# A change to a kernel

A Trainium2 kernel in raw Bass. Each change is traced through the code before it is run; then its result is given, and at the end why.

## The inputs

The reference program's inputs, by name, type and shape:

~~~text
x: float32 [1354, 256]
adj: float32 [1354, 1354]
L0_gnn_Wq: float32 [256, 256]
L0_gnn_bq: float32 [256]
L0_gnn_Wk: float32 [256, 256]
L0_gnn_bk: float32 [256]
L0_gnn_Wv: float32 [256, 256]
L0_gnn_bv: float32 [256]
L1_gnn_W_sa: float32 [256, 256]
L1_gnn_a_sa: float32 [1, 512]
L1_gnn_W_gcnb: float32 [256, 256]
L1_gnn_b_gcnb: float32 [256]
L1_gnn_Wa: float32 [1, 512]
L1_gnn_ba: float32 [1]
L1_gnn_Wb: float32 [1, 512]
L1_gnn_bb: float32 [1]
L2_gnn_W: float32 [256, 256]
L2_gnn_b: float32 [256]
L3_gnn_W: float32 [256, 256]
L3_gnn_U: float32 [256, 256]
~~~

## The kernel

This version passes the check below. Parts that the changes do not touch are left out, as marked.

~~~python
from contextlib import ExitStack
import concourse.bass as bass
from concourse import mybir
ALU = mybir.AluOpType
ACT = mybir.ActivationFunctionType
AX_X = mybir.AxisListType.X
F32 = mybir.dt.float32
F32R = mybir.dt.float32r
BF16 = mybir.dt.bfloat16
P = 128
N = 1354
D = 256
C = D // P
NB = -(-N // P)
LAST = N - (NB - 1) * P
W = D + 2
WA = D + 4
BANK = 512
PER = BANK // P
NG = -(-NB // PER)
NT = NG * NB
CW = [min(BANK, N - g * BANK) for g in range(NG)]
# ... lines 23 to 25 left out
RING = 3
# ... lines 27 to 32 left out
def rows(b):
    return LAST if b == NB - 1 else P
def blocks(g):
    return range(g * PER, min((g + 1) * PER, NB))
def last_of(g):
    return blocks(g)[-1] + 1
# ... lines 39 to 42 left out
        self.scores, self.shifts, self.moved, self.values, self.sums = scores, shifts, moved, values, sums
B0 = Banks([0, 1], [2, 3], [3, 7], [6, 5], [4, 5, 6, 7])
B3 = Banks([4, 5], [6, 7], [6, 7], [1, 2], [0, 1, 2, 3])
TURNED = [[2, 4, 1, 0] + [2, 4] * 3 + [2], [3, 3, 7, 3, 7, 3, 7, 3, 3, 3, 3], [7, 3] * 4 + [7, 6, 7], [3, 4] * 4 + [3, 0, 3]]
XB_BANKS, XA_BANKS = [4, 5, 6, 7], [0, 1, 2, 3]
# ... lines 48 to 53 left out
def graph_layers_kernel(nc, x, adjT, wq, wk, wvT, wsa, wgcn, w2, w3, w3T, u3T, asa, cols, rws, eye, out):
    with ExitStack() as ctx:
        def sb(name, shape, dt=F32, home=ctx):
            return home.enter_context(nc.sbuf_tensor(name, shape, dt))
        def sem(name):
            return ctx.enter_context(nc.semaphore(name))
        def sems(name, n):
            return [sem(f"{name}{k}") for k in range(n)]
        def f(ap):
            return ap.bitcast(F32)
        x_sb = sb("x_sb", [P, NB, D])
        adjT_sb = sb("adjT_sb", [P, NB, N])
# ... lines 66 to 83 left out
        wb_hi, wb_lo = sb("wb_hi", [P, C, W], F32R), sb("wb_lo", [P, C, W], F32R)
        raw_a, raw_b = sb("raw_a", [P, C, WA]), sb("raw_b", [P, C, W])
        gram = sb("gram", [P, C, D])
        w3T_sb, u3T_sb = sb("w3T_sb", [P, C, D]), sb("u3T_sb", [P, C, D])
        rows_sb = sb("rows_sb", [P, 3 * D + 2])
# ... lines 89 to 98 left out
        r_all = sb("r_all", [P, NG * PER])
        mx = sb("mx", [P, 2, PER])
        mxr = sb("mxr", [P, 2, PER])
# ... lines 102 to 108 stand in the diff
        rs1 = sb("rs1", [P, NB])
        rsi = sb("rsi", [P, NB])
        sal = sb("sal", [P, NB])
        deg = sb("deg", [P, NB])
        rdeg = sb("rdeg", [P, NB])
        hT = [t[:, 0:C * N].rearrange("p (c n) -> p c n", c=C) for t in (big_hi, big_lo)]
        g = [t[:, :].rearrange("p (b w) -> p b w", w=W) for t in (big_hi, big_lo)]
        tT = [t[:, 0:C * N].rearrange("p (c n) -> p c n", c=C) for t in (mid_hi, mid_lo)]
        hb = [t[:, :].rearrange("p (b c n) -> p b c n", c=C, n=P) for t in (mid_hi, mid_lo)]
        at = [t[:, 0:RING * BANK].rearrange("p (r n) -> p r n", r=RING) for t in (mid_hi, mid_lo)]
        def staged(k):
            return s_sb[:, k, :].rearrange("p (c n) -> p c n", c=C)
        wq_sb, wk_sb = staged(11), staged(12)
        bq_rep = s_sb[:, 14, 0:C * P].rearrange("p (c n) -> p c n", c=C)
# ... lines 123 to 129 stand in the diff
        def slot3(n):
            k = n % SLOTS3
            return (s_sb[:, k, :] if k < SLOTS else more[:, k - SLOTS, :])[0:rows(n % NB), 0:CW[n // NB]]
        def sum1(n):
            return s_sb[0:rows(n % NB), 9 + n % 6, 0:CW[n // NB]]
        def ring(t, n):
            return t[0:rows(n % NB), n % RING, 0:CW[n // NB]]
# ... lines 137 to 142 stand in the diff
            if layer in (0, 3):
                return [t[:, :, b * P:b * P + rows(b)] for t in hT]
            return [t[:, b, :, 0:rows(b)] for t in hb]
        ps = ctx.enter_context(nc.psum_tensor("ps", [P, 8, BANK], F32))
# ... lines 147 to 150 left out
        cols_in, ident_in, w_in, wv_in, lw_in, row_in = (sem(n) for n in ("cols_in", "ident_in", "w_in", "wv_in", "lw_in",
                                                                          "row_in"))
        wsa_in, wg_in, w2_in, w3_in, asa_in = (sem(n) for n in ("wsa_in", "wg_in", "w2_in", "w3_in", "asa_in"))
        x_in, a_in = sems("x_in", NG), sems("a_in", 6)
        out_sent, pads_set, consts_set, prep_v = sem("out_sent"), sem("pads_set"), sem("consts_set"), sem("prep_v")
        gq_mm, rcol_mm, bcol_mm, uw_mm, gram_mm = (sem(n) for n in ("gq_mm", "rcol_mm", "bcol_mm", "uw_mm", "gram_mm"))
        rcol_set, bqk_set, uw_set, gram_set, wlr_set, wext_set = (
            sem(n) for n in ("rcol_set", "bqk_set", "uw_set", "gram_set", "wlr_set", "wext_set"))
        whi, wlo = sems("whi", 7), sems("wlo", 7)
        st, mv, veps, rstd, ln = (sem(n) for n in ("st", "mv", "veps", "rstd", "ln"))
        zd, zt, hhi, hlo = (sem(n) for n in ("zd", "zt", "hhi", "hlo"))
        x_add = sems("x_add", 4)
        t_mm, t_hi, t_lo = sems("t_mm", 2), sems("t_hi", 2), sems("t_lo", 2)
        v_mm, vhi, vlo = sems("v_mm", 2), sems("vhi", 2), sem("vlo")
        s_mm, s_add, s_max, s_sub = sems("s_mm", 2), sems("s_add", 2), sems("s_max", 2), sems("s_sub", 2)
        mt_mm, mx_red, mx_sum, mx_set, mb_mm = (sems("mt_mm", 2), sems("mx_red", 2), sem("mx_sum"), sems("mx_set", 2),
                                                sems("mb_mm", 2))
        phi, pf, plo, agg = sem("phi"), sems("pf", 2), sem("plo"), sems("agg", 2)
        bv_add, rinv_set = sem("bv_add"), sems("rinv_set", 2)
        idle_set = sem("idle_set")
# ... lines 171 to 177 stand in the diff
        zz_set, zz_max, t2_set, ez_set, al_set, ral_set, t2_scaled = (
            sem(n) for n in ("zz_set", "zz_max", "t2_set", "ez_set", "al_set", "ral_set", "t2_scaled"))
        rs_set, rsi_set, sal_set, joined, th_set = (sem(n) for n in ("rs_set", "rsi_set", "sal_set", "joined", "th_set"))
        p2_mm, biased, h2hi, h2lo, mask2, agg2 = (sem(n) for n in ("p2_mm", "biased", "h2hi", "h2lo", "mask2", "agg2"))
        eye_add, w_set, tot_add, tot_mm = sem("eye_add"), sem("w_set"), sem("tot_add"), sem("tot_mm")
        def wait(eng, s, value):
            if value > 0:
                eng.wait_ge(s, value)
# ... lines 186 to 191 left out
        def _(sp):
            def weight(dst, src, signal):
                sp.dma_start(dst, src.rearrange("(c p) n -> p c n", p=P)).then_inc(signal, 16)
            def x_part(b0, b1, signal):
                sp.dma_start(x_sb[:, b0:b1, :],
                             x[b0 * P:b1 * P, :].rearrange("(b p) d -> p b d", p=P)).then_inc(signal, 16)
            def adj_part(gi, j0, j1, signal):
                at_ = slice(gi * BANK, gi * BANK + CW[gi])
                sp.dma_start(adjT_sb[:, j0:j1, at_], adjT[:, j0:j1, at_]).then_inc(signal, 16)
# ... lines 201 to 209 left out
            sp.dma_start(x_sb[0:LAST, NB - 1, :], x[(NB - 1) * P:N, :]).then_inc(x_in[2], 16)
# ... lines 211 to 214 left out
            sp.dma_start(rows_sb[:, :], rws.partition_broadcast(P)).then_inc(row_in, 16)
# ... lines 216 to 227 left out
            for b in range(NB):
                sp.wait_ge(x_add[3], b + 1)
# ... lines 230 to 232 left out
        def _(pool):
# ... lines 234 to 237 left out
            def norm(layer, gi):
                b0, b1 = blocks(gi)[0], last_of(gi)
                pool.wait_ge(veps, NG * layer + gi + 1)
                pool.tensor_tensor(mr_all[:, b0:b1, 1], mr_all[:, b0:b1, 1], mhalf[:, 0:1].broadcast_to((P, b1 - b0)),
                                   ALU.pow).then_inc(rstd, 1)
                pool.wait_ge(rstd, NG * layer + gi + 1)
                pool.tensor_tensor(mr_all[:, b0:b1, 0], mr_all[:, b0:b1, 0], mr_all[:, b0:b1, 1],
                                   ALU.mult).then_inc(ln, 1)
            def add_bv(b):
                pool.wait_ge(zd, b + 1)
                pool.tensor_tensor(x_sb[0:rows(b), b, :], x_sb[0:rows(b), b, :], bv_row[0:rows(b), :],
                                   ALU.add).then_inc(bv_add, 1)
            for gi in range(NG):
                norm(0, gi)
            pool.wait_ge(row_in, 16)
            pool.tensor_scalar(bv_row, bv_row, 0.5, None, ALU.add).then_inc(half_add, 1)
            pool.wait_ge(half_add, 1)
            for b in range(NB):
                add_bv(b)
            norm(1, 0)
            norm(1, 1)
            def sides(gi):
# ... lines 260 to 273 stand in the diff
            adj_lo(1)
            adj_lo(3)
            adj_lo(5)
            adj_lo(7)
            sides(2)
            for k in range(LEAD, NT + LEAD):
                if k + 1 < NT and (k + 1) % 2:
# ... lines 281 to 285 left out
            def values2_lo(b):
                pool.wait_ge(h2hi, b + 1)
                pool.tensor_tensor(v_lo[0:rows(b), b, 0:D], vb[0:rows(b), b % 4, :], f(v_hi[0:rows(b), b, 0:D]),
                                   ALU.subtract).then_inc(h2lo, 1)
            def plus_eye(b):
                r, n = rows(b), (b // PER) * NB + b
                pool.wait_ge(mask2, n + 1)
                pool.tensor_tensor(adjT_sb[0:r, b, b * P:b * P + r], adjT_sb[0:r, b, b * P:b * P + r], ident[0:r, 0:r],
                                   ALU.add).then_inc(eye_add, 1)
# ... lines 295 to 308 left out
            def add_total(n):
                gi, j = n // NB, n % NB
                pool.wait_ge(w_set, n + 1)
                if j:
                    wait(pool, tot_add, 10 * gi + j - 1)
                    r = total[0:rows(j), gi % 2, 0:CW[gi]]
                    pool.tensor_tensor(r, r, slot3(n), ALU.add).then_inc(tot_add, 1)
# ... lines 316 to 318 left out
        def _(act):
            def split(k, dst, src, scale=1.0):
                act.activation(dst, src, ACT.Copy, scale=scale).then_inc(whi[k], 1)
            def z(b, layer):
                act.wait_ge(ln, NG * layer + b // PER + 1)
                wait(act, zt, NB * layer + b - 3)
                act.activation(z_buf[:, b % 4, :], x_sb[:, b, :], ACT.Identity, bias=mr_all[:, b, 0:1],
                               scale=mr_all[:, b, 1:2]).then_inc(zd, 1)
            def h_hi(b, layer):
                act.wait_ge(zt, NB * layer + b + 1)
                if layer == 1 and b == 0:
                    act.wait_ge(s_mm[0], NT)
                if layer == 2 and b == 0:
                    act.wait_ge(xb_mm, NT)
                act.activation(h_block(b, layer)[0], turned(b, layer)[:, :, 0:rows(b)], ACT.Relu).then_inc(hhi, 1)
            def t_hi_part(gi, a):
                for m, bank in enumerate((B3 if a else B0).moved):
                    dst = tT[0][:, m, gi * BANK:gi * BANK + CW[gi]]
                    act.wait_ge(t_mm[a], 2 * gi + m + 1)
                    if a:
                        act.activation(dst, ps[:, bank, 0:CW[gi]], ACT.Copy, scale=TINY).then_inc(t_hi[a], 1)
                    else:
                        act.activation(dst, ps[:, bank, 0:CW[gi]], ACT.Identity, bias=bqk[:, m:m + 1]).then_inc(t_hi[a], 1)
            def values(b, a):
# ... lines 343 to 345 left out
                act.activation(dst, ps[0:rows(b), bank, 0:D], ACT.Copy).then_inc(vhi[a], 1)
            def exps(n):
                act.wait_ge(s_sub[0], n + 1)
                wait(act, agg[0], n - 2)
                act.activation(ring(p_hi, n), slot(n), ACT.Exp, scale=2.0).then_inc(phi, 1)
                act.activation(slot(n), slot(n), ACT.Exp, scale=2.0).then_inc(pf[0], 1)
            def nonzero(k):
                wait(act, nz_sum, k)
                if k == 0:
                    act.wait_ge(wext_set, 1)
                    for part in a_in:
                        act.wait_ge(part, 16)
                act.activation(nz[0:rows(k), 0:N], adjT_sb[0:rows(k), k, :], ACT.Sign).then_inc(nz_set, 1)
            def degree(k):
                u = nz[0:rows(k), 0:N]
                act.wait_ge(nz_set, k + 1)
# ... lines 362 to 369 stand in the diff
                act.activation(sx[0:rows(b), b, :], ps[0:rows(b), bank, D:WA], ACT.Copy).then_inc(sx_set, 1)
                act.wait_ge(agg[0], 2 * NB + b + 1)
                act.activation(v_hi[0:rows(b), b, 0:D], ps[0:rows(b), bank, 0:D], ACT.Copy).then_inc(h1hi, 1)
            def lay_left(gi):
                act.wait_ge(left_mm, gi + 1)
                act.wait_ge(plo, 2 * SLOTS + gi + 1)
                bank = item_bank("left", gi)
                act.activation(left[:, gi, 0:CW[gi]], ps[:, bank, 0:CW[gi]], ACT.Copy).then_inc(left_set, 1)
                b0, b1 = blocks(gi)[0], last_of(gi)
                act.wait_ge(sx_set, b1)
                act.activation(e_left[:, b0:b1], sx[:, b0:b1, 1], ACT.Exp, scale=SLOPE).then_inc(el_set, 1)
# ... lines 381 to 398 left out
                    t_hi_part(1, 0)
                if s == 9:
                    t_hi_part(2, 0)
# ... lines 402 to 408 stand in the diff
                        nonzero((s - 13) // 2)
                if s == 14:
                    act.wait_ge(wext_set, 1)
                    act.wait_ge(wsa_in, 16)
                    act.wait_ge(t_mm[0], 2 * NG)
# ... lines 414 to 418 left out
                    split(3, wb_hi[:, :, :], raw_b[:, :, :])
                if 33 <= s < 37:
# ... lines 421 to 426 stand in the diff
                    z(s - 36, 1)
                    h1_hi(s - 40)
# ... lines 429 to 433 left out
                    lay_left(0)
            def adj_hi(n):
# ... lines 436 to 442 stand in the diff
                j = n % NB
                act.wait_ge(right_set, j // PER + 1)
# ... lines 445 to 450 stand in the diff
                act.activation(ez[:, b0:b1, :], zz[:, b0:b1, :], ACT.Exp, scale=-1.0).then_inc(ez_set, 1)
            def scale_b(gi):
                act.wait_ge(ral_set, gi + 1)
                for b in blocks(gi):
                    u, r = t2[0:rows(b), gi % 2, b % PER, :], rows(b)
                    act.wait_ge(t2_set, b + 1)
                    act.activation(u, u, ACT.Copy, scale=ral[0:r, b, 1:2]).then_inc(t2_scaled, 1)
            def tanh(gi):
                for b in blocks(gi):
                    u = t2[0:rows(b), gi % 2, b % PER, :]
# ... lines 461 to 490 left out
            lay_left(2)
            adj_hi(8)
# ... lines 493 to 498 stand in the diff
                    exp1(m + 2)
                for gi in range(NG):
                    if k == NB * gi + 12:
                        gates_exp(gi)
                    if k == NB * gi + 14:
# ... lines 504 to 509 stand in the diff
                    split(4, wa_hi[:, :, 0:D], raw_a[:, :, 0:D])
                if 27 <= k < 31:
# ... lines 512 to 516 left out
                if k == 36:
                    act.wait_ge(uw_mm, 1)
                    act.activation(gram[:, :, :], ps[:, 4, :].rearrange("p (c n) -> p c n", c=C),
                                   ACT.Copy).then_inc(uw_set, 1)
                if k == 39:
                    act.wait_ge(gram_mm, 1)
                    act.activation(gram[:, :, :], ps[:, 5, :].rearrange("p (c n) -> p c n", c=C),
                                   ACT.Copy).then_inc(gram_set, 1)
            def values2(b):
                act.wait_ge(biased, b + 1)
                act.wait_ge(xa_mm, NT)
                act.activation(v_hi[0:rows(b), b, 0:D], vb[0:rows(b), b % 4, :], ACT.Copy).then_inc(h2hi, 1)
# ... lines 529 to 588 left out
        def _(dve):
# ... lines 590 to 614 left out
            def t_lo_part(gi, a):
                for m, bank in enumerate((B3 if a else B0).moved):
# ... lines 617 to 622 left out
                    else:
                        dve.scalar_tensor_tensor(out=tT[1][:, m, at_], in0=ps[:, bank, 0:CW[gi]], scalar=bqk[:, m:m + 1],
                                                 in1=f(tT[0][:, m, at_]), op0=ALU.add, op1=ALU.subtract).then_inc(
                                                     t_lo[a], 1)
            def values_lo(b):
# ... lines 628 to 630 left out
                dve.tensor_tensor(v_lo[0:r, b, 0:D], ps[0:r, bank, 0:D], f(v_hi[0:r, b, 0:D]), ALU.subtract).then_inc(vlo, 1)
            def add(n):
                gi, j = n // NB, n % NB
                dve.wait_ge(a_in[(0 if j < 3 else 1 if j < 6 else 2 if j < 9 else 3) if gi == 0 else 3 + gi], 16)
                dve.wait_ge(s_mm[0], n + 1)
                wait(dve, plo, n - SLOTS + 1)
                if n == 11:
                    dve.wait_ge(bcol_mm, 1)
                dve.tensor_tensor(slot(n), ps[0:rows(j), B0.scores[n % 2], 0:CW[gi]], adj_tile(n),
                                  ALU.add).then_inc(s_add[0], 1)
            def top(gi, a, op):
# ... lines 642 to 647 left out
                if a == 0:
                    r = r_all[:, gi * PER:gi * PER + k]
                    dve.wait_ge(mx_red[0], gi + 1)
                    dve.tensor_tensor(mxr[:, gi % 2, 0:k], mxr[:, gi % 2, 0:k], r, ALU.add).then_inc(mx_sum, 1)
                    dve.wait_ge(mx_sum, gi + 1)
                    dve.tensor_tensor(mx[:, gi % 2, 0:k], mxr[:, gi % 2, 0:k], r, ALU.subtract).then_inc(mx_set[0], 1)
            def running(n, a, op):
# ... lines 655 to 658 left out
                m, mine = m_sb[0:rows(j), gi % 2, 0:CW[gi]], slot3 if a else slot
                if j == 1:
                    wait(dve, mt_mm[a], gi - 1)
# ... lines 662 to 665 left out
            def shift(n, a):
                gi, j = n // NB, n % NB
                bank, mine = (B3 if a else B0).shifts[gi % 2], slot3 if a else slot
                dve.wait_ge(mb_mm[a], gi + 1)
                dve.wait_ge(s_max[a], 10 * (gi + 1))
                dve.tensor_tensor(mine(n), mine(n), ps[0:rows(j), bank, 0:CW[gi]], ALU.subtract).then_inc(s_sub[a], 1)
            def weights_lo(n):
                dve.wait_ge(pf[0], n + 1)
                wait(dve, agg[0], n - 2)
                dve.tensor_tensor(ring(p_lo, n), slot(n), f(ring(p_hi, n)), ALU.subtract).then_inc(plo, 1)
# ... lines 676 to 693 stand in the diff
                dve.tensor_tensor(v_lo[0:r, b, 0:D], ps[0:r, bank, 0:D], f(v_hi[0:r, b, 0:D]),
                                  ALU.subtract).then_inc(h1lo, 1)
            dve.memset(m_sb[:, :, :], 0.0).then_inc(idle_set, 1)
            dve.memset(f(v_hi[:, :, D:D + 1]), 1.0)
            dve.memset(f(v_hi[:, :, D + 1:W]), 0.0)
            dve.memset(f(v_lo[:, :, D:W]), 0.0)
            dve.memset(raw_b[:, :, D + 1:W], 0.0)
            dve.memset(ones[:, :], 1.0)
            dve.memset(deg[:, :], 1.0)
            dve.memset(r_all[:, :], 0.0)
            dve.memset(sx[:, :, :], 0.0)
            dve.memset(zz[:, :, :], 0.0)
            dve.memset(rs1[:, :], 1.0)
            dve.wait_ge(cols_in, 16)
            for c in range(C):
                dve.tensor_copy(bq_rep[:, c, :], bq_col[:, c:c + 1].broadcast_to((P, P)))
            dve.tensor_copy(raw_a[:, :, D + 2:D + 3], cols_sb[:, 3, :].unsqueeze(2))
            dve.tensor_copy(raw_a[:, :, D + 3:WA], cols_sb[:, 5, :].unsqueeze(2)).then_inc(prep_v, 1)
            def first_stats(gi):
                dve.wait_ge(x_in[gi], 32 if gi == NG - 1 else 16)
# ... lines 714 to 719 left out
            for b in range(4):
                dve.tensor_scalar(z_buf[:, b, :], x_sb[:, b, :], mr_all[:, b, 1:2], mr_all[:, b, 0:1], ALU.mult,
                                  ALU.add).then_inc(zd, 1)
# ... lines 723 to 737 left out
            def weights1():
# ... lines 739 to 741 left out
                for c in range(C):
                    for s in range(2):
                        wait(dve, wlr_set, 2 * c + s)
# ... lines 745 to 760 left out
            def weights1_b():
                dve.wait_ge(wlo[1], 1)
                dve.tensor_copy(raw_b[:, :, D:D + 1], cols_sb[:, 2, :].unsqueeze(2))
                dve.tensor_copy(raw_b[:, :, D + 1:W], cols_sb[:, 4, :].unsqueeze(2)).then_inc(wext_set, 1)
            for s in range(NB, NT + LAG - 1):
# ... lines 766 to 793 left out
                if s == 38:
                    stats(7, 1)
                    for b in range(4, 8):
# ... lines 797 to 802 stand in the diff
                    h1_lo(s - 40)
                if 42 <= s < 46:
# ... lines 805 to 817 stand in the diff
                    dve.wait_ge(plo, NT)
                dve.tensor_scalar(sum1(n), adj_tile(n), 0.0, FAR, ALU.is_equal, ALU.mult).then_inc(masked, 1)
            def ramp(n):
                gi, j = n // NB, n % NB
                dve.wait_ge(masked, n + 1)
                dve.wait_ge(left_set, gi + 1)
                dve.wait_ge(sx_set, j + 1)
                dve.scalar_tensor_tensor(out=sum1(n), in0=left[0:rows(j), gi, 0:CW[gi]], scalar=sx[0:rows(j), j, 0:1],
                                         in1=sum1(n), op0=ALU.add, op1=ALU.max).then_inc(ramp_done, 1)
            def e_lo_part(n):
                dve.wait_ge(e_f, n + 1)
# ... lines 829 to 845 stand in the diff
                dve.wait_ge(ez_set, gi + 1)
                dve.tensor_scalar(ez[:, b0:b1, :], ez[:, b0:b1, :], 1.0, None, ALU.add).then_inc(al_set, 1)
                dve.wait_ge(al_set, gi + 1)
                dve.reciprocal(ral[:, b0:b1, :], ez[:, b0:b1, :]).then_inc(ral_set, 1)
            def join(gi):
# ... lines 851 to 860 stand in the diff
                dve.tensor_tensor(sal[:, b0:b1], ral[:, b0:b1, 0], rsi[:, b0:b1], ALU.mult).then_inc(sal_set, 1)
                dve.wait_ge(sal_set, gi + 1)
                for b in blocks(gi):
                    r, bank, u = rows(b), XA_BANKS[b % PER], t2[0:rows(b), gi % 2, b % PER, :]
                    dve.wait_ge(t2_scaled, b + 1)
                    dve.scalar_tensor_tensor(out=u, in0=ps[0:r, bank, 0:D], scalar=sal[0:r, b:b + 1], in1=u, op0=ALU.mult,
                                             op1=ALU.add).then_inc(joined, 1)
            def add_gated(gi):
                for b in blocks(gi):
                    r = rows(b)
                    dve.wait_ge(th_set, b + 1)
                    dve.scalar_tensor_tensor(out=x_sb[0:r, b, :], in0=t2[0:r, gi % 2, b % PER, :], scalar=0.5,
                                             in1=x_sb[0:r, b, :], op0=ALU.mult, op1=ALU.add).then_inc(x_add[1], 1)
            h1_lo(4)
            add_out(2)
            for b in blocks(2):
                stats(b, 1)
            for b in blocks(2):
# ... lines 879 to 903 left out
            for k in range(LEAD, NT + LEAD):
                m = k - LEAD
                for gi in range(NG):
# ... lines 907 to 910 left out
                if m + 1 < NT:
                    e_lo_part(m + 1)
                if m + 3 < NT:
                    mask(m + 3)
                    ramp(m + 3)
                if k + 1 < NT and (k + 1) % 2 == 0:
                    adj_lo(k + 1)
                for gi in range(NG):
                    if k == NB * gi + 13:
                        gates(gi)
                    if gi < 2 and k == NB * gi + 21:
                        add_gated(gi)
# ... lines 923 to 928 stand in the diff
                    h_lo(k - 36, 2)
            def bias2(b):
                r, bank = rows(b), P2_BANKS[b % 2]
                dve.wait_ge(p2_mm, b + 1)
                wait(dve, h2lo, b - 3)
                dve.tensor_tensor(vb[0:r, b % 4, :], ps[0:r, bank, 0:D], b2_row[0:r, :], ALU.add).then_inc(biased, 1)
            def mask_2(n):
                wait(dve, agg2, n - 5)
                dve.wait_ge(xa_mm, NT)
                dve.tensor_scalar(mask_tile(n), adj_tile(n), 0.0, None, ALU.not_equal).then_inc(mask2, 1)
            def out2(gi):
                dve.wait_ge(agg2, NB * (gi + 1))
                for b in blocks(gi):
                    r, bank = rows(b), G2_BANKS[gi][b % PER]
                    dve.wait_ge(rdeg_set, 1)
                    dve.scalar_tensor_tensor(out=x_sb[0:r, b, :], in0=ps[0:r, bank, 0:D], scalar=rdeg[0:r, b:b + 1],
                                             in1=x_sb[0:r, b, :], op0=ALU.mult, op1=ALU.add).then_inc(x_add[2], 1)
# ... lines 946 to 1046 left out
        def _(pe):
# ... lines 1048 to 1071 left out
            def values(b, a):
# ... lines 1073 to 1075 left out
                if a:
                    wait(pe, vhi[1], b - 1)
                else:
                    wait(pe, vlo, b - 1)
                n = D if a else W
                project(ps[0:rows(b), bank, 0:n], b, layer, (wb_hi, wb_lo), n).then_inc(v_mm[a], 1)
            def make_t(gi, a):
                layer = 3 if a else 0
                pe.wait_ge(hlo, NB * layer + last_of(gi))
                for m, bank in enumerate((B3 if a else B0).moved):
                    wait(pe, t_lo[a], 2 * (gi - 1) + m + 1)
# ... lines 1087 to 1092 left out
            def score(n, a):
                gi, j = n // NB, n % NB
                banks, layer = (B3, 3) if a else (B0, 0)
                pe.wait_ge(t_lo[a], 2 * gi + 2)
                pe.wait_ge(hlo, NB * layer + (max(j + 1, 8) if a else j + 1))
                wait(pe, s_add[a], n - 1)
# ... lines 1099 to 1103 left out
                ins.then_inc(s_mm[a], 1)
            def turn_max(gi, a):
                bank = (B3 if a else B0).shifts[gi % 2]
                pe.wait_ge(s_max[a], 10 * (gi + 1))
                if gi == 2:
                    pe.wait_ge(s_sub[a], NB)
                    if a:
                        pe.wait_ge(rinv_set[1], PER)
                for b in blocks(gi):
# ... lines 1113 to 1115 left out
            def spread_max(gi, a):
                bank = (B3 if a else B0).shifts[gi % 2]
                pe.wait_ge(mx_set[a], gi + 1)
                for b in blocks(gi):
                    k = b % PER
# ... lines 1121 to 1129 stand in the diff
                    mine = slice((b % PER) * P, (b % PER) * P + rows(b))
                    out_ap = ps[0:rows(b), banks[b % PER], 0:cols_]
                    pe.matmul(out_ap, left_[0][0:k, n % RING, mine], right_[0][0:k, j, 0:cols_], start=(j == 0), stop=False)
                    pe.matmul(out_ap, left_[0][0:k, n % RING, mine], right_[1][0:k, j, 0:cols_], start=False, stop=False)
                before_lo()
                for b in blocks(gi):
                    mine = slice((b % PER) * P, (b % PER) * P + rows(b))
                    ins = pe.matmul(ps[0:rows(b), banks[b % PER], 0:cols_], left_[1][0:k, n % RING, mine],
                                    right_[0][0:k, j, 0:cols_], start=False, stop=(j == NB - 1))
                return ins
            def aggregate0(n):
                gi = n // NB
                pe.wait_ge(phi, n + 1)
                if n == 0:
                    pe.wait_ge(hlo, NB)
                    pe.wait_ge(vlo, NB)
                    pe.wait_ge(t_lo[0], 2 * NG)
                weighted(n, B0.sums, (p_hi, p_lo), (v_hi, v_lo), W, lambda: pe.wait_ge(plo, n + 1),
                         x_add[0]).then_inc(agg[0], 1)
# ... lines 1149 to 1184 left out
            def item(kind, b):
# ... lines 1186 to 1192 left out
                else:
# ... lines 1194 to 1196 left out
                    elif kind_ == "h":
                        pe.wait_ge(h1lo, b_ + 1)
                        pe.wait_ge(sx_set, b_ + 1)
                    else:
                        pe.wait_ge(left_set, b_ + 1)
                return bank
            def project_g(b):
# ... lines 1204 to 1206 left out
                project(ps[0:rows(b), bank, 0:W], b, 1, (wb_hi, wb_lo), W).then_inc(g_mm, 1)
# ... lines 1208 to 1212 left out
            def lay_left(gi):
                bank = item("left", gi)
                pe.wait_ge(sx_set, last_of(gi))
# ... lines 1216 to 1218 left out
                ins.then_inc(left_mm, 1)
            for s in range(NB, NT + LAG):
# ... lines 1221 to 1231 left out
                if s == 37:
                    pe.wait_ge(x_add[0], 2 * PER)
# ... lines 1234 to 1245 left out
                if 45 <= s:
                    project_h(s - 41)
            def aggregate_b(n):
                gi = n // NB
                pe.wait_ge(ahi, n + 1)
                pe.wait_ge(glo, n % NB + 1)
                if n == 0:
# ... lines 1253 to 1259 stand in the diff
                pe.wait_ge(h1lo, n % NB + 1)
                if n == 0:
                    pe.wait_ge(left_set, NG)
                    pe.wait_ge(h1lo, NB)
                    pe.wait_ge(hlo, 2 * NB)
                weighted(n, XA_BANKS, (p_hi, p_lo), (v_hi, v_lo), W, lambda: pe.wait_ge(e_lo, n + 1),
# ... lines 1266 to 1268 left out
            aggregate_b(0)
            aggregate_b(1)
            turn(8, 1)
            aggregate_b(2)
            turn(9, 1)
            project_g(8)
            aggregate_b(3)
            turn(10, 1)
            project_g(9)
            aggregate_b(4)
            project_g(10)
            aggregate_b(5)
            project_h(8)
            project_h(9)
            aggregate_b(6)
            project_h(10)
# ... lines 1285 to 1293 stand in the diff
                    turn(0, 2)
                    turn(1, 2)
                if k == 37:
# ... lines 1297 to 1301 left out
                if k == 35:
                    pe.wait_ge(lw_in, 32)
                    pe.wait_ge(t2_set, NB)
# ... lines 1305 to 1308 left out
            def project2(b):
                pe.wait_ge(hlo, 2 * NB + b + 1)
                pe.wait_ge(wlo[4], 1)
                if b < 2:
                    pe.wait_ge(t2_set, NB)
# ... lines 1314 to 1317 left out
            def aggregate2(n):
# ... lines 1319 to 1327 left out
                if n == 2 * NB:
                    pe.wait_ge(x_add[2], PER)
# ... lines 1330 to 1364 left out
            def aggregate3(n):
# ... lines 1366 to 1371 left out
                if n % NB == 0:
                    wait(pe, x_add[3], last_of(gi - 1) if gi else 0)
# ... lines 1374 to 1386 left out
            for s in range(NT + LAG):
# ... lines 1388 to 1391 left out
                if s == 0:
                    pe.wait_ge(x_add[2], NB)
# ... lines 1394 to 1404 left out
                for gi in range(NG):
                    if s == NB * gi + 11:
                        if gi < 2:
                            pe.wait_ge(t_lo[1], 2 * NG)
# ... lines 1409 to 1413 left out
                for gi in range(NG):
# ... lines 1415 to 1417 left out
def kernel(**inputs):
    import numpy as _np
    import concourse.bacc as _bacc
    from concourse import mybir as _mybir
    from concourse.bass_utils import run_bass_kernel_spmd as _run
# ... lines 1423 to 1428 stand in the diff
        "wsa": a["L1_gnn_W_sa"], "wgcn": a["L1_gnn_W_gcnb"], "w2": a["L2_gnn_W"],
        "w3": a["L3_gnn_W"], "w3T": a["L3_gnn_W"].T, "u3T": a["L3_gnn_U"].T,
        "asa": a["L1_gnn_a_sa"].reshape(2, D),
# ... lines 1432 to 1442 left out
    args.append(nc.dram_tensor("out_dram", (N, D), _mybir.dt.float32, kind="ExternalOutput").ap())
# ... lines 1444 to 1446 left out
~~~

## The check

Each version is built for the chip and then run in the instruction-level simulator with its race detector on. The run must end, and the outputs must be finite and agree with the reference within bounds. A version can fail by a data race, a semaphore race, a deadlock, NaN or inf, wrong values, a read of memory that it has not written, or a refusal by the build. The simulator fills memory that was never written with NaN and refuses most reads of bytes that still belong to an earlier tile.

## Change 1, to the kernel above

~~~diff
--- before.py
+++ after.py
@@ -102,7 +102,6 @@
         rinv = sb("rinv", [P, NB])
         sx = sb("sx", [P, NB, 4])
         minus_r, e_left = sb("minus_r", [P, NB]), sb("e_left", [P, NB])
-        ext = sb("ext", [P, NB, 2])
         zz = sb("zz", [P, NB, 2])
         ez = sb("ez", [P, NB, 2])
         ral = sb("ral", [P, NB, 2])
@@ -123,7 +122,7 @@
         left = s_sb[:, 0:3, :]
         t2 = s_sb[:, 3:7, :].rearrange("p (u h) (b d) -> p u (h b) d", u=2, d=D)
         vb = m_sb[:, :, :].rearrange("p u (h d) -> p (u h) d", d=D)
-        bv_row, b2_row, bg_row, bab = rows_sb[:, 0:D], rows_sb[:, D:2 * D], rows_sb[:, 2 * D:3 * D], rows_sb[:, 3 * D:]
+        bv_row, b2_row, g_row = rows_sb[:, 0:D], rows_sb[:, D:2 * D], rows_sb[:, 2 * D:]
         bq_col, bk_col = cols_sb[:, 0, :], cols_sb[:, 1, :]
         def slot(n):
             return s_sb[0:rows(n % NB), n % SLOTS, 0:CW[n // NB]]
@@ -137,6 +136,13 @@
         def adj_tile(n):
             gi, j = n // NB, n % NB
             return adjT_sb[0:rows(j), j, gi * BANK:gi * BANK + CW[gi]]
+        def rows_b(j):
+            return rows(j) + (1 if j == NB - 1 else 0)
+        def adj_ring(t, n):
+            return t[0:rows_b(n % NB), n % RING, 0:CW[n // NB]]
+        def adj_tile_b(n):
+            gi, j = n // NB, n % NB
+            return adjT_sb[0:rows_b(j), j, gi * BANK:gi * BANK + CW[gi]]
         def mask_tile(n):
             return (p_hi if n % 6 < 3 else p_lo)[0:rows(n % NB), n % 3, 0:CW[n // NB]]
         def h_block(b, layer):
@@ -171,7 +177,7 @@
         nz_set, nz_sum, rdeg_set = sem("nz_set"), sem("nz_sum"), sem("rdeg_set")
         g_mm, ghi, glo, h_mm, h1hi, h1lo, sx_set = (
             sem(n) for n in ("g_mm", "ghi", "glo", "h_mm", "h1hi", "h1lo", "sx_set"))
-        left_mm, left_set, ext_set, half_add = sem("left_mm"), sem("left_set"), sem("ext_set"), sem("half_add")
+        left_mm, left_set, half_add, row_hi, row_lo = (sem(n) for n in ("left_mm", "left_set", "half_add", "row_hi", "row_lo"))
         right_set, el_set, el_eps = sem("right_set"), sem("el_set"), sem("el_eps")
         ahi, alo, alo_odd, xb_mm, xa_mm = sem("ahi"), sem("alo"), sem("alo_odd"), sem("xb_mm"), sem("xa_mm")
         masked, ramp_done, e_hi, e_f, e_lo = (sem(n) for n in ("masked", "ramp_done", "e_hi", "e_f", "e_lo"))
@@ -260,14 +266,12 @@
                 b0, b1 = blocks(gi)[0], last_of(gi)
                 pool.wait_ge(sx_set, b1)
                 pool.tensor_scalar(minus_r[:, b0:b1], sx[:, b0:b1, 0], -SLOPE, None, ALU.mult).then_inc(right_set, 1)
-                pool.tensor_tensor(ext[:, b0:b1, :], sx[:, b0:b1, 2:4], bab.unsqueeze(1).broadcast_to((P, b1 - b0, 2)),
-                                   ALU.add).then_inc(ext_set, 1)
                 pool.wait_ge(el_set, gi + 1)
                 pool.tensor_scalar(e_left[:, b0:b1], e_left[:, b0:b1], EPS, None, ALU.mult).then_inc(el_eps, 1)
             def adj_lo(n):
                 pool.wait_ge(ahi, n + 1)
                 wait(pool, xb_mm, n - 2)
-                pool.tensor_tensor(ring(at[1], n), adj_tile(n), f(ring(at[0], n)), ALU.subtract).then_inc(alo_odd, 1)
+                pool.tensor_tensor(adj_ring(at[1], n), adj_tile_b(n), f(adj_ring(at[0], n)), ALU.subtract).then_inc(alo_odd, 1)
             sides(0)
             norm(1, 2)
             sides(1)
@@ -362,8 +366,14 @@
                 act.activation(u, u, ACT.Square, accum_out=deg[0:rows(k), k:k + 1]).then_inc(nz_sum, 1)
             def g_hi(b):
                 act.wait_ge(g_mm, b + 1)
+                if b == NB - 1:
+                    act.wait_ge(row_lo, 1)
                 bank = item_bank("g", b)
                 act.activation(g[0][0:rows(b), b, :], ps[0:rows(b), bank, 0:W], ACT.Copy).then_inc(ghi, 1)
+            def g_row_hi():
+                act.wait_ge(row_in, 16)
+                act.wait_ge(s_mm[0], NT)
+                act.activation(g[0][64:LAST + 1, NB - 1, :], g_row[64:LAST + 1, :], ACT.Copy).then_inc(row_hi, 1)
             def h1_hi(b):
                 act.wait_ge(h_mm, b + 1)
                 bank = item_bank("h", b)
@@ -402,7 +412,7 @@
             for s in range(NB, NT + 13):
                 if s >= 13:
                     exps(s - 13)
-                if 13 <= s < 13 + 2 * NB:
+                if 13 <= s < 23:
                     if (s - 13) % 2:
                         degree((s - 13) // 2)
                     else:
@@ -421,6 +431,8 @@
                     z(s - 33, 1)
                 if 36 <= s < 40:
                     h_hi(s - 36, 1)
+                if s == 36:
+                    g_row_hi()
                 if 37 <= s < 41:
                     g_hi(s - 37)
                 if 40 <= s < 44:
@@ -436,7 +448,7 @@
                 wait(act, xb_mm, n - 2)
                 if n < RING:
                     act.wait_ge(h_mm, 2 * n + 2)
-                act.activation(ring(at[0], n), adj_tile(n), ACT.Copy).then_inc(ahi, 1)
+                act.activation(adj_ring(at[0], n), adj_tile_b(n), ACT.Copy).then_inc(ahi, 1)
             def exp1(n):
                 act.wait_ge(ramp_done, n + 1)
                 wait(act, xa_mm, n - 2)
@@ -445,6 +457,13 @@
                 bias = minus_r[0:rows(j), j:j + 1]
                 act.activation(ring(p_hi, n), sum1(n), ACT.Exp, bias=bias, scale=SLOPE - 1.0).then_inc(e_hi, 1)
                 act.activation(sum1(n), sum1(n), ACT.Exp, bias=bias, scale=SLOPE - 1.0).then_inc(e_f, 1)
+            def empty_b(gi):
+                act.wait_ge(zz_set, gi + 1)
+                for b in blocks(gi):
+                    if gi == 2:
+                        act.wait_ge(x_add[1], b % PER + 1)
+                    act.activation(t2[0:rows(b), gi % 2, b % PER, :], ps[0:rows(b), XB_BANKS[b % PER], 0:D],
+                                   ACT.Copy).then_inc(t2_set, 1)
             def gates_exp(gi):
                 b0, b1 = blocks(gi)[0], last_of(gi)
                 act.wait_ge(zz_max, gi + 1)
@@ -493,6 +512,9 @@
             adj_hi(9)
             for k in range(LEAD, NT + LEAD):
                 m = k - LEAD
+                for gi in range(NG):
+                    if k == NB * gi + 11:
+                        empty_b(gi)
                 if k + 2 < NT:
                     adj_hi(k + 2)
                 if m + 2 < NT:
@@ -504,6 +526,11 @@
                         scale_b(gi)
                     if gi < 2 and k == NB * gi + 20:
                         tanh(gi)
+                if 10 <= k < 22:
+                    if k % 2:
+                        degree(k // 2)
+                    else:
+                        nonzero(k // 2)
                 if k == 16:
                     act.wait_ge(w2_in, 16)
                     act.wait_ge(h_mm, NB)
@@ -676,18 +703,22 @@
             def add_out(gi):
                 dve.wait_ge(agg[0], NB * (gi + 1))
                 dve.wait_ge(bv_add, NB)
+                b0, b1 = blocks(gi)[0], last_of(gi)
+                banks = slice(B0.sums[0], B0.sums[0] + b1 - b0)
+                dve.reciprocal(rinv[:, b0:b1], ps[:, banks, D]).then_inc(rinv_set[0], 1)
                 for b in blocks(gi):
                     r, bank = rows(b), B0.sums[b % PER]
-                    dve.reciprocal(rinv[0:r, b:b + 1], ps[0:r, bank, D:D + 1]).then_inc(rinv_set[0], 1)
-                for b in blocks(gi):
-                    r, bank = rows(b), B0.sums[b % PER]
-                    dve.wait_ge(rinv_set[0], b + 1)
+                    dve.wait_ge(rinv_set[0], gi + 1)
                     dve.scalar_tensor_tensor(out=x_sb[0:r, b, :], in0=ps[0:r, bank, 0:D], scalar=rinv[0:r, b:b + 1],
                                              in1=x_sb[0:r, b, :], op0=ALU.mult, op1=ALU.add).then_inc(x_add[0], 1)
             def g_lo(b):
                 r, bank = rows(b), item_bank("g", b)
                 dve.wait_ge(ghi, b + 1)
                 dve.tensor_tensor(g[1][0:r, b, :], ps[0:r, bank, 0:W], f(g[0][0:r, b, :]), ALU.subtract).then_inc(glo, 1)
+            def g_row_lo():
+                dve.wait_ge(row_hi, 1)
+                dve.tensor_tensor(g[1][64:LAST + 1, NB - 1, :], g_row[64:LAST + 1, :], f(g[0][64:LAST + 1, NB - 1, :]),
+                                  ALU.subtract).then_inc(row_lo, 1)
             def h1_lo(b):
                 r, bank = rows(b), item_bank("h", b)
                 dve.wait_ge(h1hi, b + 1)
@@ -797,6 +828,8 @@
                         aggr(b, 1)
                 if 36 <= s < 40:
                     h_lo(s - 36, 1)
+                if s == 37:
+                    g_row_lo()
                 if 37 <= s < 41:
                     g_lo(s - 37)
                 if 40 <= s < 44:
@@ -805,13 +838,10 @@
                     h_lo(s - 38, 1)
                 if 43 <= s < 47:
                     g_lo(s - 39)
-                if s == 45:
-                    dve.wait_ge(nz_sum, NB)
-                    dve.reciprocal(rdeg[:, :], deg[:, :]).then_inc(rdeg_set, 1)
             def adj_lo(n):
                 dve.wait_ge(ahi, n + 1)
                 wait(dve, xb_mm, n - 2)
-                dve.tensor_tensor(ring(at[1], n), adj_tile(n), f(ring(at[0], n)), ALU.subtract).then_inc(alo, 1)
+                dve.tensor_tensor(adj_ring(at[1], n), adj_tile_b(n), f(adj_ring(at[0], n)), ALU.subtract).then_inc(alo, 1)
             def mask(n):
                 wait(dve, e_lo, n - 5)
                 if n == 0:
@@ -829,17 +859,12 @@
                 wait(dve, xa_mm, n - 2)
                 dve.tensor_tensor(ring(p_lo, n), sum1(n), f(ring(p_hi, n)), ALU.subtract).then_inc(e_lo, 1)
             def sums_b(gi):
+                b0, b1 = blocks(gi)[0], last_of(gi)
+                banks = slice(XB_BANKS[0], XB_BANKS[0] + b1 - b0)
                 dve.wait_ge(xb_mm, NB * (gi + 1))
-                dve.wait_ge(ext_set, gi + 1)
-                for b in blocks(gi):
-                    r, bank = rows(b), XB_BANKS[b % PER]
-                    dve.tensor_tensor(zz[0:r, b, :], ps[0:r, bank, D:W], ext[0:r, b, :], ALU.add).then_inc(zz_set, 1)
-                    if gi == 2:
-                        dve.wait_ge(x_add[1], b % PER + 1)
-                    dve.tensor_tensor(t2[0:r, gi % 2, b % PER, :], ps[0:r, bank, 0:D], bg_row[0:r, :],
-                                      ALU.add).then_inc(t2_set, 1)
-                b0, b1 = blocks(gi)[0], last_of(gi)
-                dve.wait_ge(zz_set, b1)
+                dve.wait_ge(sx_set, b1)
+                dve.tensor_tensor(zz[:, b0:b1, :], ps[:, banks, D:W], sx[:, b0:b1, 2:4], ALU.add).then_inc(zz_set, 1)
+                dve.wait_ge(zz_set, gi + 1)
                 dve.tensor_scalar(zz[:, b0:b1, :], zz[:, b0:b1, :], -87.0, None, ALU.max).then_inc(zz_max, 1)
             def gates(gi):
                 b0, b1 = blocks(gi)[0], last_of(gi)
@@ -851,10 +876,9 @@
                 b0, b1 = blocks(gi)[0], last_of(gi)
                 dve.wait_ge(xa_mm, NB * (gi + 1))
                 dve.wait_ge(el_eps, gi + 1)
-                for b in blocks(gi):
-                    r, bank = rows(b), XA_BANKS[b % PER]
-                    dve.tensor_tensor(rs1[0:r, b:b + 1], ps[0:r, bank, D:D + 1], e_left[0:r, b:b + 1], ALU.add).then_inc(rs_set, 1)
-                dve.wait_ge(rs_set, b1)
+                banks = slice(XA_BANKS[0], XA_BANKS[0] + b1 - b0)
+                dve.tensor_tensor(rs1[:, b0:b1], ps[:, banks, D], e_left[:, b0:b1], ALU.add).then_inc(rs_set, 1)
+                dve.wait_ge(rs_set, gi + 1)
                 dve.reciprocal(rsi[:, b0:b1], rs1[:, b0:b1]).then_inc(rsi_set, 1)
                 dve.wait_ge(rsi_set, gi + 1)
                 dve.wait_ge(ral_set, gi + 1)
@@ -923,6 +947,9 @@
                     if gi < 2 and NB * gi + 22 <= k < NB * gi + 26:
                         stats(gi * PER + k - NB * gi - 22, 2)
                         aggr(gi * PER + k - NB * gi - 22, 2)
+                if k == 25:
+                    dve.wait_ge(nz_sum, NB)
+                    dve.reciprocal(rdeg[:, :], deg[:, :]).then_inc(rdeg_set, 1)
                 if k == 18:
                     split_lo(4, wa_lo[:, :, 0:D], raw_a[:, :, 0:D], wa_hi[:, :, 0:D])
                 if 36 <= k < 40:
@@ -1121,9 +1148,9 @@
                     ins = pe.transpose(ps[:, bank, k * P:(k + 1) * P], mx[:, gi % 2, k:k + 1].broadcast_to((P, P)),
                                        ident[:, :])
                 ins.then_inc(mb_mm[a], 1)
-            def weighted(n, banks, left_, right_, cols_, before_lo, emptied):
+            def weighted(n, banks, left_, right_, cols_, before_lo, emptied, depth=rows):
                 gi, j = n // NB, n % NB
-                k = rows(j)
+                k = depth(j)
                 for b in blocks(gi):
                     if j == 0 and b >= PER:
                         pe.wait_ge(emptied, b - PER + 1)
@@ -1253,7 +1280,7 @@
                     pe.wait_ge(hlo, NB + 8)
                     pe.wait_ge(x_add[0], NB)
                 weighted(n, XB_BANKS, at, g, W, lambda: pe.wait_ge(alo_odd if n % 2 else alo, n // 2 + 1),
-                         t2_set).then_inc(xb_mm, 1)
+                         t2_set, rows_b).then_inc(xb_mm, 1)
             def aggregate_a(n):
                 gi = n // NB
                 pe.wait_ge(e_hi, n + 1)
@@ -1285,9 +1312,11 @@
             lay_left(2)
             aggregate_b(7)
             for k in range(LEAD, NT + LEAD):
-                if k < NT:
+                if k < NT and k % NB:
                     aggregate_b(k)
                 aggregate_a(k - LEAD)
+                if k < NT and k % NB == 0:
+                    aggregate_b(k)
                 if k == 35:
                     pe.wait_ge(t2_set, 8)
                     pe.wait_ge(joined, 8)
@@ -1423,6 +1452,7 @@
     a = {k: _np.asarray(v) for k, v in inputs.items()}
     padded = _np.zeros((NB * P, N), a["adj"].dtype)
     padded[:N] = a["adj"].T
+    padded[N] = 1.0
     laid = {
         "x": a["x"], "adjT": padded.reshape(NB, P, N).transpose(1, 0, 2),
         "wq": a["L0_gnn_Wq"], "wk": a["L0_gnn_Wk"], "wvT": a["L0_gnn_Wv"].T,
~~~

### Trace

1. The diff in order.
 - `ext` and its buffer go.
 - `bg_row`, `bab` become `g_row = rows_sb[:, 2 * D:]`.
 - `rows_b`, `adj_ring`, `adj_tile_b` are new.
 - Semaphore `ext_set` goes; `row_hi`, `row_lo` come.
 - Pool: the `ext` add goes; `adj_lo` takes the wider tile.
 - ACT: `g_hi` gains a wait, `g_row_hi` is new, the degree work is split over two loops, `adj_hi` is widened, and `empty_b` writes `t2`.
 - DVE: one wide reciprocal in `add_out`, `g_row_lo`, later `rdeg`, wider `adj_lo`, wide `sums_b` and `join`.
 - PE: `weighted` gains `depth`; `aggregate_b(k)` moves after `aggregate_a` at k = 11 and 22.
 - Host: `padded[N] = 1.0`.

2. Shapes of the bias row. NB = 11 and LAST = 1354 - 1280 = 74, so `rows_b(10)` = 75. Host row 1354 lands in block 10, partition 74. `rows_sb` has 3D + 2 = 770 columns, so `g_row` is 258 = W wide, holding the old bg then bab. The product therefore adds 1.0 * g_row to every output row, columns D:W included, which replaces both `bg_row` and `bab`. Pool adds 0.5 only to columns 0:256. Of the printed layer 0 to 2 code, these readers of `adjT_sb` (`nonzero`, `mask_tile`, `plus_eye`) stop at rows(j) = 74.

3. Who writes partition 74 of g block 10? `g_row_hi` writes `g[0][64:75, 10, :]` and `g_row_lo` writes `g[1]` likewise. All operands start at partition 64, one quadrant, so the two SBUF inputs of the subtract are in the same quadrant, as the Trainium skill's VectorE page wants. Partitions 64..73 are overwritten later by `g_hi(10)`, which waits `row_lo` 1. `g_lo(10)` waits `ghi` 11, reached only after that, so the DVE write-after-write is ordered too. PE waits `glo` 11 before `aggregate_b(10)`, covering both halves.

4. Does the early write hit live hT data? Block 10 of g is columns 2580..2837 of `big_hi`; hT reaches 2707. `g_row_hi` waits `s_mm[0]` 33, the last layer 0 score, and `row_hi` passes this to DVE. Values and t parts precede, through `vlo` and `t_lo` in `aggregate0(0)` or the scores' own waits in PE order.

5. Does that wait stall a queue? At s = 36 ACT has just issued `h_hi(0, 1)`, which itself waits `s_mm[0]` NT. DVE `g_row_lo` at s = 37 stands before `g_lo(0)`, which needs an ACT instruction issued after `g_row_hi`. Both new waits are weaker than neighbours already there.

6. Widened ring. Slots of `at` get 75 partitions for n = 10, 21, 32. `adj_hi` writes 75, both `adj_lo` forms 75, and PE reads k = 75 from `at` and g. `adjT_sb` is loaded on all partitions and ACT waited every `a_in` in `nonzero(0)` at s = 13. The reuse wait `xb_mm` n - 2 is unchanged.

7. Wide reciprocal. For gi = 2 `banks` = 4..6 and block 10 sits in bank 6 with 74 rows written. Are partitions 74..127 of column D unwritten? Group 1 put block 6, 128 rows, width W = 258, into bank 6, and the PSUM page of the Trainium skill says a starting matmul clears bits, not data. The old value is a softmax sum, positive. The result there is finite and never read. For gi = 0 all four banks are full.

8. Bank reuse after it. DVE waits `rinv_set[0]` gi + 1 before any `x_add[0]`, and PE starts bank 4 of the next group on `x_add[0]`. So the four-bank read is over. The count is 1 per group, 3 in all; the printed waits match.

9. `sums_b`. Operands are [P, n, 2] from PSUM and [P, n, 2] from `sx`, only one PSUM tensor. `sx` was zeroed everywhere, and partitions 74..127 of bank 6 hold group 1 values. Clamp at -87 keeps Exp finite. `zz_set` now counts 1, 2, 3 and both waits ask gi + 1.

10. `join` reads banks 0..3, or 0..2 at gi = 2, with `e_left` full height. Bank 2 holds block 6's old column D. `rs_set` gi + 1 is waited before `joined` rises, so no bank is refilled under the read.

11. `empty_b`. ACT waits `zz_set` gi + 1, which carries `xb_mm`, and reads after DVE has finished its read of the same banks. PE refills bank 4 only on `t2_set` 1, so the earlier DVE read is covered as well. `t2` lies over slots 3..6 of `s_sb`; ACT passed `plo` above 2 * SLOTS in `lay_left`, beyond their last use. At gi = 2 the half u = 0 is reused after `x_add[1]` 1, 2, 3. `t2_set` still totals 11.

12. Can the new ACT wait close a cycle? `adj_hi(8)`, `adj_hi(9)`, then `adj_hi(k + 2)` gives LEAD = 8. At k = 11 ACT waits for `sums_b(0)`, needing `xb_mm` 11, from PE at k = 10. That needs `ahi` 11 (ACT k = 8) and `alo` 6 (DVE k = 9). The call of `sums_b` is left out; whether it stands at DVE k = 11 or 12, DVE needs at most `e_f` 5 and `ahi` 13, both from ACT k = 10. PE at k = 11 runs `aggregate_a(3)` with `e_lo` 4 from DVE k = 10, then `aggregate_b(11)` with `t2_set`. The swap lets `xa_mm` advance before the wait. At k = 22 the pattern repeats; at k = 33 the wait on `x_add[1]` was served at DVE k = 21.

13. Degree work. s = 13..22 gives nonzero 0..4 and degree 0..4; k = 10..21 gives 5..10 for both. Each k is covered once, and `nz_set`, `nz_sum` reach 11. `rdeg` at k = 25 waits `nz_sum` 11, issued by ACT at k = 21. Its reader `out2` comes later, and `plus_eye` follows `mask_2`, behind that DVE wait. Where `nz` lives is in left-out lines; the later use of its memory cannot be checked here. Printed users of that phase such as `t2`, `left`, `sum1`, `z_buf` and `raw_a` are named elsewhere.

14. `ext_set` has no printed waiter left. New PSUM reads spanning banks use the free axes, and partitions come from dim 0.

15. Weighing: no printed line fails. The riskiest new accesses are the full-height PSUM reads of block 10, closed by group 1's 128-row write in the same banks, and the bias row, closed by `row_lo` and `ghi`. The residue is the placement of `nz`. The forecast is a pass.

Verdict before the run: it passes the check (chance of passing: 83 in 100).

### Result

The version passed the check.

## Why change 1 passed

A near version failed with a data race:

~~~text
PsumBankConflict: PSUM bank conflict (core 0): DVE READ(ps) and the earlier Activation READ(ps) both use PSUM bank 4, partitions 0-31, and nothing orders them: the earlier instruction is Activation instruction #202 and engine DVE is only synchronized with Activation instructions through #197.
Prior Instruction I-817 : ACT Activation wait:S[xb_mm]>=11 out=[dt.float32@s_sb_set+1536:[[7680, 128], [1, 256]]] in=[dt.float32@ps_set+2048:[[4096, 128], [1, 256]], 0, 1, 0] func=ActivationFunctionType.Copy  update:S[t2_set]++1
[cut]
~~~

From that version to this one:

~~~diff
--- before.py
+++ after.py
@@ -459,5 +459,5 @@
                 act.activation(sum1(n), sum1(n), ACT.Exp, bias=bias, scale=SLOPE - 1.0).then_inc(e_f, 1)
             def empty_b(gi):
-                act.wait_ge(xb_mm, NB * (gi + 1))
+                act.wait_ge(zz_set, gi + 1)
                 for b in blocks(gi):
                     if gi == 2:
@@ -1277,5 +1277,4 @@
                 pe.wait_ge(ahi, n + 1)
                 pe.wait_ge(glo, n % NB + 1)
-                wait(pe, zz_set, gi)
                 if n == 0:
                     pe.wait_ge(hlo, NB + 8)
~~~

The place most likely to break is the emptying of the layer 1 banks. `sums_b` on DVE reads `ps[:, banks, D:W]` over all of a group's `XB_BANKS`. `empty_b` on ACT copies columns 0:D out of the same banks. Disjoint columns do not help: the Trainium skill's PSUM page says that any two engines on one bank and quadrant collide, reads against reads included.

In the near version `empty_b` waited `act.wait_ge(xb_mm, NB * (gi + 1))`, the same event `sums_b` waits for, so nothing ordered the two reads. The message shows this: the ACT Copy with `wait:S[xb_mm]>=11` and update `t2_set` read bank 4, partitions 0-31, and DVE's read (likely the wide add of `sums_b`) was synchronized with Activation only through #197, not #202.

Here `act.wait_ge(zz_set, gi + 1)` starts the copies only after the wide add has finished. That add increments `zz_set` once per group, so the count is exact, and the add itself follows `xb_mm`.

The near version also had `wait(pe, zz_set, gi)` to keep PE from refilling under DVE's read. It is no longer needed: `weighted` waits for `t2_set` before each refill, and the first `t2_set` of a group follows `zz_set`. No cycle arises, since `sums_b` needs nothing that ACT issues after `empty_b`.

The trace in hindsight. The forecast was right. Step 11 decided it: ACT "reads after DVE has finished its read of the same banks", and the refill on `t2_set` covers the DVE read too. Step 12 added that the wait closes no cycle.

One slip, in step 2: "readers of `adjT_sb` (`nonzero`, `mask_tile`, `plus_eye`)". `mask_tile` is a view of `p_hi` or `p_lo`; the reader in `mask_2` is `adj_tile`, which does stop at 74 rows.

Among the steps resting on left-out lines: 10 (the `emptied` argument of `aggregate_a`), 11 (the value of `SLOTS`), 12 (where `sums_b` is called) and 13 (where `nz` lives). The pass settles these doubts for the simulator, the home of `nz` included; the chip is not run.

To carry over. When a PSUM evacuation is split between two engines on one bank and quadrant, check that one engine's reads wait for the other's completion, not merely for the matmul, even if their columns are disjoint. Check too that the semaphore which releases the bank to PE follows both reads.
